# A change to a kernel

A Trainium2 kernel in Tile for eight cores. Each change is traced through the code before it is run; then its result is given, and at the end why.

## The inputs

From the reference program:

~~~python
kernel_name = 'mk_xattn_ffn_d1_seqx_r2_d0a17a'
~~~

The reference program's inputs, by name, type and shape, before any split over the cores:

~~~text
x: bfloat16 [4, 1024, 1024]
ctx_2048: bfloat16 [4, 1024, 1024]
mask_Bx1xS2_ff0: bfloat16 [4, 1, 1024]
L0_ffn_router_w: bfloat16 [32, 1024]
L0_ffn_e_bias: bfloat16 [32]
L0_ffn_W_gate: bfloat16 [32, 1024, 512]
L0_ffn_W_up: bfloat16 [32, 1024, 512]
L0_ffn_W_down: bfloat16 [32, 512, 1024]
L0_ffn_shared_gate: bfloat16 [1024, 1024]
L0_ffn_shared_up: bfloat16 [1024, 1024]
L0_ffn_shared_down: bfloat16 [1024, 1024]
~~~

## The kernel

This version passes the check below. Lines that stand in the diff are not repeated here, as marked.

~~~python
import concourse.bass as bass
from concourse import mybir
from concourse.libnrt import PhysicalAddress, get_dma_mask_from_physical, logical_to_physical_core_id
A = mybir.ActivationFunctionType
ALU = mybir.AluOpType
AX = mybir.AxisListType
BF = mybir.dt.bfloat16
F32 = mybir.dt.float32
I32 = mybir.dt.int32
U32 = mybir.dt.uint32
ALL = ("core_a", "core_b", "hbm")
GROUPS = [list(range(8))]
CAP = 160
SPLIT = float(2**20 + 1)
ROUND16 = float(1.5 * 2**27)
SUBN = float(1.5 * 2**14)
def input_shard_spec():
    return {
        "x": (("core_a", "core_b"), "hbm", None),
        "ctx_2048": (("core_a", "core_b"), None, None),
        "mask_Bx1xS2_ff0": (("core_a", "core_b"), None, None),
        "L0_ffn_W_gate": (ALL, None, None),
        "L0_ffn_W_up": (ALL, None, None),
        "L0_ffn_W_down": (ALL, None, None),
        "L0_ffn_shared_gate": (ALL, None),
        "L0_ffn_shared_up": (ALL, None),
        "L0_ffn_shared_down": (ALL, None),
    }
def to_rank(arm, r):
    ph = logical_to_physical_core_id(arm.logical - arm.logical % 8 + r, arm.node_id_4, trn_type="TRN2")
    return PhysicalAddress.from_phys(ph, node_id=arm.node_id_4), get_dma_mask_from_physical(arm.pa.phys, ph)
def kernel(tc, ins, outs):
    nc = tc.nc
    out = outs[0].rearrange("b s d -> (b s) d")
    pid = nc.vector.partition_id()
    ag_x = nc.dram_tensor("ag_x", [4096, 1024], BF)
    y_all = nc.dram_tensor("y_all", [32 * CAP, 1024], BF)
    from contextlib import ExitStack
    with ExitStack() as ctx:
        cp = ctx.enter_context(tc.sbuf_pool(name="consts", bufs=1))
        G = ctx.enter_context(tc.sbuf_pool(name="G", bufs=1))
        P = ctx.enter_context(tc.psum_pool(name="P", bufs=1))
# ... lines 43 to 69 stand in the diff
            nc.sync.dma_start(out=sr[:], in_=ins[f"L0_ffn_shared_{nm}"][:, :])
            sraw.append(sr)
        rw = buf([32, 1024], BF, "rw", 62)
        nc.sync.dma_start(out=rw[:], in_=ins["L0_ffn_router_w"][:, :])
        eb_b = cp.tile([128, 32], BF, name="eb_b")
        nc.sync.dma_start(out=eb_b[:], in_=ins["L0_ffn_e_bias"].rearrange("(o e) -> o e", o=1).to_broadcast([128, 32]))
        ones_f = cp.tile([128, 128], F32, name="ones_f")
        nc.vector.memset(ones_f[:], 1.0)
        ident_f = cp.tile([128, 128], F32, name="ident_f")
        nc.gpsimd.affine_select(out=ident_f[:], in_=ones_f[:], pattern=[[-1, 128]], compare_op=ALU.is_equal, fill=0.0, base=0, channel_multiplier=1)
        ident = cp.tile([128, 128], BF, name="ident")
        nc.vector.tensor_copy(ident[:], ident_f[:])
        ones_b = cp.tile([128, 128], BF, name="ones_b")
        nc.vector.memset(ones_b[:], 1.0)
        tri = cp.tile([128, 128], BF, name="tri")
        nc.gpsimd.affine_select(out=tri[:], in_=ones_b[:], pattern=[[1, 128]], compare_op=ALU.is_gt, fill=0.0, base=0, channel_multiplier=-1)
# ... lines 86 to 100 stand in the diff
        nc.gpsimd.memset(scan0[:], 1.0)
        nc.gpsimd.memset(scan0[:, :, 0:1], 0.0)
        selj = cp.tile([40, 5, 128], BF, name="selj")
        selv = buf([40, 5, 128], F32, "selv", 144)
        nc.gpsimd.iota(selv[:].rearrange("r j (q s) -> r j q s", s=16), pattern=[[-8, 5], [-1, 8], [0, 16]], base=0, channel_multiplier=1, allow_small_or_imprecise_dtypes=True)
        nc.vector.tensor_scalar(selj[:], selv[:], 0.0, None, ALU.is_equal)
        blkv = cp.tile([40, 4, 16], F32, name="blkv")
        blkm = cp.tile([40, 2, 4, 16], F32, name="blkm")
        nc.gpsimd.iota(blkv[:], pattern=[[-10, 4], [0, 16]], base=0, channel_multiplier=1, allow_small_or_imprecise_dtypes=True)
        nc.vector.tensor_scalar(blkm[:, 0], blkv[:], 0.0, None, ALU.is_ge)
        blkm2 = cp.tile([40, 4, 16], F32, name="blkm2")
        nc.vector.tensor_scalar(blkm2[:], blkv[:], 9.0, None, ALU.is_le)
        nc.vector.tensor_tensor(blkm[:, 0], blkm[:, 0], blkm2[:], ALU.mult)
        nc.vector.tensor_scalar(blkm[:, 1], blkm[:, 0], 128.0, None, ALU.mult)
        bselv = cp.tile([128, 16], I32, name="bselv")
        nc.gpsimd.iota(bselv[:], pattern=[[-1, 16]], base=16, channel_multiplier=1, allow_small_or_imprecise_dtypes=True)
        nc.vector.tensor_scalar(bselv[:], bselv[:], 15, None, ALU.bitwise_and)
        bsel = cp.tile([128, 16], F32, name="bsel")
        nc.vector.tensor_scalar(bsel[:], bselv[:], 0.0, None, ALU.is_equal)
        sx = cp.tile([128, 4], F32, name="sx")
        vx = cp.tile([128, 4], F32, name="vx")
        nm1 = cp.tile([128, 4], F32, name="nm1")
        xmx = cp.tile([128, 4], F32, name="xmx")
        xmn = cp.tile([128, 4], F32, name="xmn")
        for t in range(4):
            jk = buf([128, 1024], BF, "jk1", 148, 2)
            nc.scalar.activation(jk[:], xt[:, t], A.Identity, accum_out=sx[:, t:t + 1])
        for u in range(0, 4, 2):
            for op, dst in ((ALU.max, xmx), (ALU.min, xmn)):
                m1 = buf([128, 2, 512], BF, "m1", 152, 2)
                nc.vector.tensor_tensor(m1[:], xt[:, u:u + 2, 0:512], xt[:, u:u + 2, 512:1024], op)
                nc.vector.tensor_tensor(m1[:, :, 0:256], m1[:, :, 0:256], m1[:, :, 256:512], op)
                nc.vector.tensor_tensor(m1[:, :, 0:128], m1[:, :, 0:128], m1[:, :, 128:256], op)
                nc.vector.tensor_tensor(m1[:, :, 0:64], m1[:, :, 0:64], m1[:, :, 64:128], op)
                nc.vector.tensor_reduce(dst[:, u:u + 2], m1[:, :, 0:64], AX.X, op)
            nc.vector.tensor_scalar(nm1[:, u:u + 2], sx[:, u:u + 2], -1.0 / 1024, None, ALU.mult)
        for t in range(4):
# ... lines 138 to 152 stand in the diff
        dmn = cp.tile([128, 4], F32, name="dmn")
        nc.vector.tensor_tensor(dmx[:], xmx[:], nm1[:], ALU.add)
        nc.vector.scalar_tensor_tensor(dmn[:], xmn[:], -1.0, nm1[:], ALU.mult, ALU.subtract)
# ... lines 156 to 166 stand in the diff
        for i in range(3):
            tp = tpp()
# ... lines 169 to 182 stand in the diff
        nc.tensor.transpose(pmT[:], pmx[:], ident_f[:])
        gm = cp.tile([2, 1], F32, name="gm")
        nc.vector.tensor_reduce(gm[:], pmT[:], AX.X, ALU.max)
        gdiag = cp.tile([2, 2], F32, name="gdiag")
        nc.vector.tensor_scalar(gdiag[:], ident_f[0:2, 0:2], gm[:, 0:1], None, ALU.mult)
        gb = misc([128, 2])
# ... lines 189 to 266 stand in the diff
        rs = cp.tile([128, 4], F32, name="rs")
        nb = cp.tile([128, 4], F32, name="nb")
# ... lines 269 to 278 stand in the diff
            nc.vector.tensor_scalar(rs[:, c], var[:, c], 1.0 / 1024, 1e-5, ALU.mult, ALU.add)
            nc.gpsimd.tensor_tensor(rs[:, c], rs[:, c], mhalf[:, c], ALU.pow)
# ... lines 281 to 287 stand in the diff
                send_x(t)
            tp = tpp()
            for k in range(8):
                nc.tensor.transpose(tp[:, k * 128:(k + 1) * 128], x1n[:, t, k * 128:(k + 1) * 128], ident[:])
            nc.scalar.copy(x1nT[:, :, t * 128:(t + 1) * 128], tp[:].rearrange("p (k c) -> p k c", k=8))
            tp = tpp()
            for k in range(8):
                nc.tensor.transpose(tp[:, k * 128:(k + 1) * 128], lo[:, k * 128:(k + 1) * 128], ident[:])
            loT = buf([128, 8, 128], BF, "loT", 160, 2)
            nc.vector.tensor_copy(loT[:].rearrange("p k c -> p (k c)"), tp[:])
            pl = misc([128, 32])
            for k in range(8):
                nc.tensor.matmul(pl[:], x1nT[:, k, t * 128:(t + 1) * 128], rwT[:, k], start=(k == 0), stop=False)
            for k in range(8):
                nc.tensor.matmul(pl[:], loT[:, k], rwT[:, k], start=False, stop=(k == 7))
            nc.vector.tensor_copy(lg[:, t], pl[:])
        hS = buf([128, 8, 512], BF, "hS", 136)
        def swiglu(dst, pg, pu, n):
# ... lines 306 to 318 stand in the diff
        sc = cp.tile([128, 4, 32], F32, name="sc")
        V.tensor_tensor(sc[:], score[:], eb_b[:].unsqueeze(1).to_broadcast([128, 4, 32]), ALU.add)
        s4 = sc[:].rearrange("p t (g j) -> p t g j", j=4)
        tmp = [cp.tile([128, 4, 8], F32, name=f"gt{i}") for i in range(4)]
        V.tensor_tensor(tmp[0][:], s4[:, :, :, 0], s4[:, :, :, 1], ALU.max)
        V.tensor_tensor(tmp[1][:], s4[:, :, :, 0], s4[:, :, :, 1], ALU.min)
        V.tensor_tensor(tmp[2][:], s4[:, :, :, 2], s4[:, :, :, 3], ALU.max)
        V.tensor_tensor(tmp[3][:], s4[:, :, :, 2], s4[:, :, :, 3], ALU.min)
        V.tensor_tensor(tmp[1][:], tmp[1][:], tmp[3][:], ALU.max)
        V.tensor_tensor(tmp[3][:], tmp[0][:], tmp[2][:], ALU.min)
        V.tensor_tensor(tmp[1][:], tmp[1][:], tmp[3][:], ALU.max)
        V.tensor_tensor(tmp[0][:], tmp[0][:], tmp[2][:], ALU.max)
        gsc = cp.tile([128, 4, 8], F32, name="gsc")
        V.tensor_tensor(gsc[:], tmp[0][:], tmp[1][:], ALU.add)
        m8 = cp.tile([128, 4, 8], F32, name="m8")
        i8 = cp.tile([128, 4, 8], U32, name="i8")
        for t in range(4):
            V.max(m8[:, t], gsc[:, t])
            V.max_index(i8[:, t], m8[:, t], gsc[:, t])
        i8f = cp.tile([128, 4, 8], F32, name="i8f")
        V.tensor_copy(i8f[:], i8[:])
        gm3 = cp.tile([128, 4, 3, 8], F32, name="gm3")
        V.tensor_tensor(gm3[:], iota32[:, 0:8].unsqueeze(1).unsqueeze(1).to_broadcast([128, 4, 3, 8]),
                        i8f[:, :, 0:3].unsqueeze(3).to_broadcast([128, 4, 3, 8]), ALU.is_equal)
        gmask = cp.tile([128, 4, 8], F32, name="gmask")
        V.tensor_reduce(gmask[:], gm3[:].rearrange("p t k g -> p t g k"), AX.X, ALU.add)
        mk = cp.tile([128, 4, 32], F32, name="mk")
        V.tensor_tensor(mk[:].rearrange("p t (g j) -> p t g j", j=4), s4, gmask[:].unsqueeze(3).to_broadcast([128, 4, 8, 4]), ALU.mult)
        for t in range(4):
            V.max(m8[:, t], mk[:, t])
            V.max_index(i8[:, t], m8[:, t], mk[:, t])
        V.tensor_copy(i8f[:], i8[:])
        oh = cp.tile([128, 4, 4, 32], F32, name="oh")
        V.tensor_tensor(oh[:], iota32[:].unsqueeze(1).unsqueeze(1).to_broadcast([128, 4, 4, 32]),
                        i8f[:, :, 0:4].unsqueeze(3).to_broadcast([128, 4, 4, 32]), ALU.is_equal)
# ... lines 354 to 369 stand in the diff
        po = misc([128, 128])
        nc.tensor.matmul(po[:], tri[:], so[:].rearrange("p e t -> p (e t)"), start=True, stop=False)
        nc.tensor.matmul(po[:], ones_b[:], cso[:].rearrange("p e t -> p (e t)"), start=False, stop=True)
        pe = cp.tile([128, 4, 32], F32, name="pe")
        V.tensor_scalar(pe[:], so[:], -4096.0, 4096.0 - 7.5, ALU.mult, ALU.add)
        V.tensor_tensor(pe[:], pe[:], po[:].rearrange("p (e t) -> p e t", e=4), ALU.add)
        pa = cp.tile([128, 32, 4], BF, name="pa")
# ... lines 377 to 394 stand in the diff
        with nc.allow_low_precision(reason="integers below 128"):
            V.tensor_reduce(idb[:], idm[:].rearrange("p w e b -> p w b e"), AX.X, ALU.add)
        idp = misc([128, 5, 16])
        for j in range(5):
            nc.tensor.matmul(idp[:, j], selj[:, j], idb[:, 0], start=True, stop=False)
# ... lines 400 to 424 stand in the diff
            hE = cp.tile([128, 4, CAP], BF, name="hE", tag="hE", bufs=2)
            es = slice(e * CAP, (e + 1) * CAP)
            for mm in range(2):
                pg, pu = acc(), acc()
                for w, pt in ((wg, pg), (wu, pu)):
# ... lines 430 to 436 stand in the diff
                for h in range(2):
                    py = acc()
                    for m in range(4):
# ... lines 440 to 446 stand in the diff
                ohx = buf([128, 4, 4, 32], F32, "ohx", 60)
                V.tensor_tensor(ohx[:], oh[:], score[:].unsqueeze(2).to_broadcast([128, 4, 4, 32]), ALU.mult)
                tw = cp.tile([128, 4, 4], F32, name="tw")
                V.tensor_reduce(tw[:], ohx[:], AX.X, ALU.add)
                tws = cp.tile([128, 4], F32, name="tws")
                V.tensor_reduce(tws[:], tw[:], AX.X, ALU.add)
                V.tensor_scalar(tws[:], tws[:], 1e-20, None, ALU.add)
                V.reciprocal(tws[:], tws[:])
                V.tensor_tensor(tw[:], tw[:], tws[:].unsqueeze(2).to_broadcast([128, 4, 4]), ALU.mult)
                sel_p = buf([128, 32, 32], BF, "sel_p", 162)
                nc.gpsimd.tensor_copy(sel_p[:].rearrange("p e (r t) -> p e r t", t=4), sel_ret)
                csf = buf([128, 32, 32], BF, "csf", 62)
                V.tensor_tensor_scan(csf[:].rearrange("p e t -> p (e t)"), scan0[:].rearrange("p e t -> p (e t)"), sel_p[:].rearrange("p e t -> p (e t)"), 0.0, ALU.mult, ALU.add)
                exo = cp.tile([128, 4, 32], BF, name="exo")
                V.tensor_tensor(exo[:].rearrange("p t e -> p e t"), csf[:, :, bass.ds(pid * 4, 4)], sel[:].rearrange("p t e -> p e t"), ALU.subtract)
                pp = misc([128, 128])
                nc.tensor.matmul(pp[:], tri[:], sel[:].rearrange("p t e -> p (t e)"), start=True, stop=False)
                nc.tensor.matmul(pp[:], ones_b[:], exo[:].rearrange("p t e -> p (t e)"), start=False, stop=True)
                slx = cp.tile([128, 4, 32], F32, name="slx")
                V.tensor_copy(slx[:].rearrange("p t e -> p (t e)"), pp[:])
                ov = cp.tile([128, 4, 32], F32, name="ov")
                V.tensor_scalar(ov[:], slx[:], float(CAP), 100000.0, ALU.is_ge, ALU.mult)
                V.tensor_tensor(slx[:], slx[:], eoff[:].unsqueeze(1).to_broadcast([128, 4, 32]), ALU.add)
                V.tensor_tensor(slx[:], slx[:], ov[:], ALU.add)
                V.tensor_tensor(ohx[:], oh[:], slx[:].unsqueeze(2).to_broadcast([128, 4, 4, 32]), ALU.mult)
                slot = cp.tile([128, 4, 4], F32, name="slot")
                V.tensor_reduce(slot[:], ohx[:], AX.X, ALU.add)
                vld = cp.tile([128, 4, 4], F32, name="vld")
                V.tensor_scalar(vld[:], slot[:], 50000.0, None, ALU.is_lt)
                V.tensor_tensor(slot[:], slot[:], vld[:], ALU.mult)
                V.tensor_scalar(vld[:], vld[:], 2.5, None, ALU.mult)
                V.tensor_tensor(tw[:], tw[:], vld[:], ALU.mult)
                sloti = cp.tile([128, 16], I32, name="sloti")
                V.tensor_copy(sloti[:], slot[:].rearrange("p t k -> p (t k)"))
        for t in range(4):
# ... lines 482 to 488 stand in the diff
            cc.wait_inc(cc.sems[7 + e], inc_y[e], acquire=[y_all[:, :]])
        cc_cm.__exit__(None, None, None)
# ... lines 491 to 507 stand in the diff
                    dg = cp.tile([128, 128], BF, name="dg", tag="dg", bufs=4)
                    V.tensor_scalar(dg[:], ident[:], tw[:, t, k:k + 1], None, ALU.mult)
                    for h in range(2):
                        nc.tensor.matmul(pc[h][:], dg[:], yts[t * 4 + k][:, h * 512:(h + 1) * 512], start=(k == 0), stop=(k == 3))
# ... lines 512 to 522 stand in the diff
~~~

## The check

Each version is built for the chip and then run in the instruction-level simulator with its race detector on. The run must end, and the outputs must be finite and agree with the reference within bounds. A version can fail by a data race, a semaphore race, a deadlock, NaN or inf, wrong values, a read of memory that it has not written, or a refusal by the build. The simulator fills memory that was never written with NaN and refuses most reads of bytes that still belong to an earlier tile. Tile gives a tile its slot at its first write; tiles of one tag take their slots in the order in which the code first writes them, while other ready work may be reordered; a deadlock over slots is found when the kernel is built.

## Change 1, to the kernel above

~~~diff
--- before.py
+++ after.py
@@ -43,27 +43,33 @@
         KB = 1024
         def buf(shape, dt, name, kb, bufs=1):
             return G.tile(shape, dt, name=name, tag=name, offset=int(kb * KB), bufs=bufs)
-        def acc():
-            return P.tile([128, 512], F32, name="acc", tag="acc", bufs=4)
+        def acc(shape=(128, 512)):
+            return P.tile(list(shape), F32, name="acc", tag="acc", bufs=6)
         def tpp():
             return P.tile([128, 1024], BF, name="tpp", tag="tpp", bufs=2)
-        def misc(shape, dt=F32):
-            return P.tile(shape, dt, name="misc", tag="misc", bufs=2)
-        sT = buf([128, 8, 3, 8, 128], BF, "sT", 0)
+        misc = acc
+        sTu = buf([128, 8, 2, 8, 128], BF, "sTu", 0)
+        sTd = buf([128, 8, 8, 128], BF, "sTd", 32)
         x1nT = buf([128, 8, 512], BF, "x1nT", 48)
         x1n = buf([128, 4, 1024], BF, "x1n", 56)
         x1 = cp.tile([128, 4, 1024], F32, name="x1")
         ct = buf([128, 8, 1024], BF, "ct", 112)
         xt = buf([128, 4, 1024], BF, "xt", 128)
         xqT = buf([128, 8, 512], BF, "xqT", 136)
+        pid4 = cp.tile([128, 4], F32, name="pid4")
+        nc.vector.memset(x1[:, 0, 0:32], 0.0)
+        nc.vector.tensor_copy(pid4[:], x1[:, 0, bass.ds(pid * 4, 4)])
         xin = ins["x"][0].rearrange("(t p) d -> p t d", p=128)
         for t in range(0, 4, 2):
             nc.sync.dma_start(out=xt[:, t:t + 2], in_=xin[:, t:t + 2])
+        half = nc.sync.partition_id() % 2
+        co = buf([128, 4, 1024], BF, "co", 156)
+        nc.sync.dma_start(out=co[:], in_=ins["ctx_2048"][0, bass.ds(half * 512, 512)].rearrange("(k p) n -> p k n", p=128))
+        bias_t = buf([128, 1024], BF, "bias_t", 60)
+        nc.sync.dma_start(out=bias_t[:], in_=ins["mask_Bx1xS2_ff0"][0, 0:1, :].to_broadcast([128, 1024]))
         cin = ins["ctx_2048"][0].rearrange("(k p) n -> p k n", p=128)
         for k in range(0, 8, 2):
             nc.sync.dma_start(out=ct[:, k:k + 2], in_=cin[:, k:k + 2])
-        bias_t = buf([128, 1024], BF, "bias_t", 60)
-        nc.sync.dma_start(out=bias_t[:], in_=ins["mask_Bx1xS2_ff0"][0, 0:1, :].to_broadcast([128, 1024]))
         sraw = []
         for i, nm in enumerate(("gate", "up", "down")):
             sr = buf([128, 1024], BF, f"sraw{i}", 48 + 2 * i)
@@ -86,15 +92,17 @@
         iota32 = cp.tile([128, 32], F32, name="iota32")
         nc.gpsimd.iota(iota32[:], pattern=[[1, 32]], base=0, channel_multiplier=0, allow_small_or_imprecise_dtypes=True)
         eoff = cp.tile([128, 32], F32, name="eoff")
-        nc.gpsimd.iota(eoff[:], pattern=[[CAP, 32]], base=0, channel_multiplier=0, allow_small_or_imprecise_dtypes=True)
+        nc.gpsimd.iota(eoff[:], pattern=[[CAP, 8], [8 * CAP, 4]], base=0, channel_multiplier=0, allow_small_or_imprecise_dtypes=True)
         tok_p = cp.tile([128, 1], F32, name="tok_p")
         nc.gpsimd.iota(tok_p[:], pattern=[[0, 1]], base=0, channel_multiplier=1, allow_small_or_imprecise_dtypes=True)
         mhalf = cp.tile([128, 4], F32, name="mhalf")
         nc.vector.memset(mhalf[:], -0.5)
         iol = cp.tile([128, 16], BF, name="iol")
         nc.vector.tensor_scalar(iol[:], iota32[:, 0:16], 7.5, None, ALU.subtract)
+        iot = cp.tile([128, 32], F32, name="iot")
+        nc.gpsimd.iota(iot[:], pattern=[[1, 8], [8, 4]], base=0, channel_multiplier=0, allow_small_or_imprecise_dtypes=True)
         iob = cp.tile([128, 32], BF, name="iob")
-        nc.vector.tensor_copy(iob[:], iota32[:])
+        nc.vector.tensor_copy(iob[:], iot[:])
         io16 = cp.tile([128, 10], BF, name="io16")
         nc.vector.tensor_scalar(io16[:], iota32[:, 0:10], 16.0, None, ALU.mult)
         scan0 = cp.tile([128, 32, 32], BF, name="scan0")
@@ -138,15 +146,18 @@
             jk = buf([128, 1024], BF, "jk1", 148, 2)
             nc.scalar.activation(jk[:], xt[:, t], A.Square, bias=nm1[:, t:t + 1], accum_out=vx[:, t:t + 1])
         pm = cp.tile([128, 2], F32, name="pm")
-        half = (pid % 2) * 4
-        cm = buf([128, 4, 1024], BF, "cm", 156)
-        nc.vector.tensor_scalar(cm[:].bitcast(mybir.dt.uint16), ct[:, bass.ds(half, 4)].bitcast(mybir.dt.uint16), 0x7FFF, None, ALU.bitwise_and)
-        nc.vector.tensor_tensor(cm[:, 0:2], cm[:, 0:2], cm[:, 2:4], ALU.max)
-        nc.vector.tensor_tensor(cm[:, 0], cm[:, 0], cm[:, 1], ALU.max)
-        nc.vector.tensor_tensor(cm[:, 0, 0:512], cm[:, 0, 0:512], cm[:, 0, 512:1024], ALU.max)
-        nc.vector.tensor_tensor(cm[:, 0, 0:256], cm[:, 0, 0:256], cm[:, 0, 256:512], ALU.max)
-        nc.vector.tensor_reduce(pm[:, 1:2], cm[:, 0, 0:256], AX.X, ALU.max)
+        cu = co[:].bitcast(mybir.dt.uint16)
+        nc.vector.tensor_scalar(cu, cu, 0x7FFF, None, ALU.bitwise_and)
+        nc.vector.tensor_tensor(co[:, 0:2], co[:, 0:2], co[:, 2:4], ALU.max)
+        nc.vector.tensor_tensor(co[:, 0], co[:, 0], co[:, 1], ALU.max)
+        nc.vector.tensor_tensor(co[:, 0, 0:512], co[:, 0, 0:512], co[:, 0, 512:1024], ALU.max)
+        nc.vector.tensor_tensor(co[:, 0, 0:256], co[:, 0, 0:256], co[:, 0, 256:512], ALU.max)
+        nc.vector.tensor_reduce(pm[:, 1:2], co[:, 0, 0:256], AX.X, ALU.max)
+        for t in range(2):
+            nc.gpsimd.tensor_tensor(x1[:, t], xt[:, t], bias_t[:], ALU.add)
         rstd = cp.tile([128, 4], F32, name="rstd")
+        r448 = cp.tile([128, 4], F32, name="r448")
+        rm448 = cp.tile([128, 4], F32, name="rm448")
         nc.vector.tensor_scalar(rstd[:], vx[:], 1.0 / 1024, 1e-5, ALU.mult, ALU.add)
         nc.gpsimd.tensor_tensor(rstd[:], rstd[:], mhalf[:], ALU.pow)
         dmx = cp.tile([128, 4], F32, name="dmx")
@@ -156,11 +167,13 @@
         nc.vector.tensor_tensor(dmx[:], dmx[:], dmn[:], ALU.max)
         nc.vector.tensor_tensor(dmx[:], dmx[:], rstd[:], ALU.mult)
         nc.vector.tensor_reduce(pm[:, 0:1], dmx[:], AX.X, ALU.max)
+        nc.vector.tensor_scalar(r448[:], rstd[:], 448.0, None, ALU.mult)
+        nc.vector.tensor_tensor(rm448[:], r448[:], nm1[:], ALU.mult)
         pm_all = cp.tile([128, 8, 2], F32, name="pm_all")
         sel = cp.tile([128, 4, 32], BF, name="sel")
         sel_all = cp.tile([128, 8, 128], BF, name="sel_all")
         sTs = buf([128, 3, 8, 128], BF, "sTs", 54)
-        cc_cm = tc.collective(replica_groups=GROUPS, sems=11, shared_outs=[pm_all[:], sT[:], sel_all[:], ag_x[:, :], y_all[:, :]])
+        cc_cm = tc.collective(replica_groups=GROUPS, sems=12, shared_outs=[pm_all[:], sTu[:], sTd[:], sel_all[:], ag_x[:, :], y_all[:, :]])
         cc = cc_cm.__enter__()
         inc = cc.remote_dma_broadcast_einops(pm_all[:], pm[:], remote_sem=cc.sems[0], repeat="R p f -> S p R f")
         cc.wait_inc(cc.sems[0], inc, acquire=[pm_all[:]])
@@ -169,14 +182,16 @@
             for k in range(8):
                 nc.tensor.transpose(tp[:, k * 128:(k + 1) * 128], sraw[i][:, k * 128:(k + 1) * 128], ident[:])
             nc.scalar.copy(sTs[:, i].rearrange("p k c -> p (k c)"), tp[:])
-        inc_s = cc.remote_dma_broadcast_einops(sT[:], sTs[:], remote_sem=cc.sems[1], repeat="R p w k f -> S p R w k f")
+        inc_s = cc.remote_dma_broadcast_einops(sTu[:], sTs[:, 0:2], remote_sem=cc.sems[1], repeat="R p w k f -> S p R w k f")
+        inc_d = cc.remote_dma_broadcast_einops(sTd[:], sTs[:, 2], remote_sem=cc.sems[11], repeat="R p k f -> S p R k f")
         rwT = cp.tile([128, 8, 32], BF, name="rwT")
         tp = tpp()
         for k in range(8):
             nc.tensor.transpose(tp[:, k * 32:(k + 1) * 32], rw[:, k * 128:(k + 1) * 128], ident[0:32, 0:32])
         nc.scalar.copy(rwT[:].rearrange("p k e -> p (k e)"), tp[:, 0:256])
-        for t in range(4):
-            nc.vector.tensor_tensor(x1[:, t], xt[:, t], bias_t[:], ALU.add)
+        nc.vector.tensor_copy(x1[0:1, 2:4, 0], rstd[0:1, 0:2])
+        for t in range(2, 4):
+            nc.gpsimd.tensor_tensor(x1[:, t], xt[:, t], bias_t[:], ALU.add)
         pmx = cp.tile([128, 2], F32, name="pmx")
         nc.vector.tensor_reduce(pmx[:], pm_all[:].rearrange("p r f -> p f r"), AX.X, ALU.max)
         pmT = misc([2, 128])
@@ -189,78 +204,85 @@
         nc.tensor.matmul(gb[:], ones_f[0:2, :], gdiag[:], start=True, stop=True)
         amax = cp.tile([128, 2], F32, name="amax")
         nc.vector.tensor_scalar(amax[:], gb[:], 1e-12, None, ALU.max)
+        rec = cp.tile([128, 2], F32, name="rec")
+        nc.vector.reciprocal(rec[:], amax[:])
+        xs = cp.tile([128, 4], F32, name="xs")
+        nc.vector.tensor_scalar(xs[:], r448[:], rec[:, 0:1], None, ALU.mult)
+        xb = cp.tile([128, 4], F32, name="xb")
+        nc.vector.tensor_scalar(xb[:], rm448[:], rec[:, 0:1], None, ALU.mult)
         scl = cp.tile([128, 2], F32, name="scl")
-        nc.vector.reciprocal(scl[:], amax[:])
-        q0 = cp.tile([128, 2], F32, name="q0")
-        nc.vector.tensor_scalar(q0[:], scl[:], 448.0, None, ALU.mult)
-        qd = cp.tile([128, 2], F32, name="qd")
-        nc.vector.scalar_tensor_tensor(qd[:], q0[:], 4097.0, q0[:], ALU.mult, ALU.subtract)
-        qh = cp.tile([128, 2], F32, name="qh")
-        nc.vector.scalar_tensor_tensor(qh[:], q0[:], 4097.0, qd[:], ALU.mult, ALU.subtract)
-        ql = cp.tile([128, 2], F32, name="ql")
-        nc.vector.tensor_tensor(ql[:], q0[:], qh[:], ALU.subtract)
-        nc.vector.tensor_tensor(qh[:], qh[:], amax[:], ALU.mult)
-        nc.vector.tensor_scalar(qh[:], qh[:], -1.0, 448.0, ALU.mult, ALU.add)
-        nc.vector.tensor_tensor(ql[:], ql[:], amax[:], ALU.mult)
-        nc.vector.tensor_tensor(qh[:], qh[:], ql[:], ALU.subtract)
-        nc.vector.tensor_tensor(qh[:], qh[:], scl[:], ALU.mult)
-        nc.vector.tensor_tensor(scl[:], q0[:], qh[:], ALU.add)
+        nc.vector.tensor_scalar(scl[:], rec[:], 448.0, None, ALU.mult)
+        am, q0 = amax[:, 1:2], scl[:, 1:2]
+        qh = cp.tile([128, 1], F32, name="qh")
+        nc.vector.tensor_scalar(qh[:].bitcast(U32), q0.bitcast(U32), 0xFFFFF000, None, ALU.bitwise_and)
+        ql = cp.tile([128, 1], F32, name="ql")
+        nc.vector.tensor_tensor(ql[:], q0, qh[:], ALU.subtract)
+        c448 = cp.tile([128, 1], F32, name="c448")
+        nc.vector.memset(c448[:], 448.0)
+        nc.vector.scalar_tensor_tensor(qh[:], qh[:], am, c448[:], ALU.mult, ALU.subtract)
+        nc.vector.scalar_tensor_tensor(qh[:], ql[:], am, qh[:], ALU.mult, ALU.add)
+        nrec = cp.tile([128, 1], F32, name="nrec")
+        nc.vector.tensor_scalar(nrec[:], rec[:, 1:2], -1.0, None, ALU.mult)
+        cscl = cp.tile([128, 1], F32, name="cscl")
+        nc.vector.scalar_tensor_tensor(cscl[:], qh[:], nrec[:], q0, ALU.mult, ALU.add)
         dq = cp.tile([128, 1], F32, name="dq")
         nc.vector.tensor_tensor(dq[:], amax[:, 0:1], amax[:, 1:2], ALU.mult)
         nc.vector.tensor_scalar(dq[:], dq[:], 1.0 / (448.0 * 448.0), None, ALU.mult)
-        xs = cp.tile([128, 4], F32, name="xs")
-        nc.vector.tensor_scalar(xs[:], rstd[:], scl[:, 0:1], None, ALU.mult)
-        xb = cp.tile([128, 4], F32, name="xb")
-        nc.vector.tensor_tensor(xb[:], xs[:], nm1[:], ALU.mult)
         NM = ("gate", "up", "down")
-        def load_w(e, kb, parts=(0, 1, 2), gate=None):
+        def load_w(e, kb, parts=(0, 1, 2), gate=None, eng=nc.sync):
             for i in parts:
                 w = buf([128, 4, 1024] if i == 2 else [128, 8, 512], BF, f"w{i}{e}", kb + 8 * i)
                 if gate is not None:
-                    nc.gpsimd.tensor_copy(w[0:1, 0, 0:1], gate)
-                nc.sync.dma_start(out=w[:], in_=ins[f"L0_ffn_W_{NM[i]}"][e].rearrange("(k p) i -> p k i", p=128))
+                    nc.vector.tensor_copy(w[0:1, 0, 0:1], gate)
+                eng.dma_start(out=w[:], in_=ins[f"L0_ffn_W_{NM[i]}"][e].rearrange("(k p) i -> p k i", p=128))
                 ws[e].append(w)
         ws = [[] for _ in range(4)]
         load_w(0, 64, gate=pm_all[0:1, 0, 0:1])
-        load_w(1, 88, (0, 1), gate=pm_all[0:1, 0, 0:1])
-        nq = [0]
-        def quant(dst, src, scale, bias):
-            n = 512
-            pool = nq[0] % 3 == 2
-            nq[0] += 1
-            q = buf([128, n], F32, "q32", 148, 4)
-            nc.scalar.activation(q[:], src, A.Identity, bias=bias, scale=scale)
+        def quant(dst, src, scale, bias, pool):
+            n = 1024
             if pool:
-                c = buf([128, n], F32, "c32", 108, 2)
+                q = buf([128, n], F32, "qp32", 88, 2)
+                nc.scalar.activation(q[:], src, A.Identity, bias=bias, scale=scale)
+                c = buf([128, n], F32, "c32", 96, 2)
                 nc.scalar.activation(c[:], q[:], A.Identity, scale=SPLIT)
-                d = buf([128, n], F32, "dp32", 156, 2)
-                nc.gpsimd.tensor_tensor(d[:], c[:], q[:], ALU.subtract)
-                nc.gpsimd.tensor_tensor(dst, c[:], d[:], ALU.subtract)
-                nc.gpsimd.tensor_scalar(dst, dst, SUBN, SUBN, ALU.add, ALU.subtract)
+                nc.gpsimd.tensor_tensor(q[:], c[:], q[:], ALU.subtract)
+                nc.gpsimd.tensor_tensor(dst, c[:], q[:], ALU.subtract)
             else:
+                q = buf([128, n], F32, "q32", 148, 3)
+                nc.scalar.activation(q[:], src, A.Identity, bias=bias, scale=scale)
                 d = buf([128, n], F32, "d32", 104, 2)
                 nc.vector.scalar_tensor_tensor(d[:], q[:], SPLIT, q[:], ALU.mult, ALU.subtract)
                 nc.vector.scalar_tensor_tensor(dst, q[:], SPLIT, d[:], ALU.mult, ALU.subtract)
-                nc.vector.tensor_scalar(dst, dst, SUBN, SUBN, ALU.add, ALU.subtract)
-        for t in range(4):
+            nc.vector.tensor_scalar(dst, dst, SUBN, SUBN, ALU.add, ALU.subtract)
+        for t in (3, 0, 1, 2):
             xq = buf([128, 1024], BF, "xq", 144, 2)
-            for h in range(2):
-                quant(xq[:, h * 512:(h + 1) * 512], xt[:, t, h * 512:(h + 1) * 512], xs[:, t:t + 1], xb[:, t:t + 1])
+            quant(xq[:], xt[:, t], xs[:, t:t + 1], xb[:, t:t + 1], t == 3)
             tp = tpp()
             for k in range(8):
                 nc.tensor.transpose(tp[:, k * 128:(k + 1) * 128], xq[:, k * 128:(k + 1) * 128], ident[:])
             nc.scalar.copy(xqT[:, :, t * 128:(t + 1) * 128], tp[:].rearrange("p (k c) -> p k c", k=8))
         sums = cp.tile([128, 4, 2], F32, name="sums")
+        H = [slice(0, 512), slice(512, 1024)]
+        def add_res(t, h, ps):
+            nc.vector.scalar_tensor_tensor(x1[:, t, H[h]], ps[:], dq[:], x1[:, t, H[h]], ALU.mult, ALU.add, accum_out=sums[:, t, h:h + 1])
+        ps = [[acc() for h in range(2)] for t in range(3)]
+        qo, mo = [2, 0, 1, 5, 3, 4, 7, 6], [0, 2, 1, 3, 5, 4, 7, 6]
+        for i in range(10):
+            if i < 8:
+                quant(ct[:, qo[i]], ct[:, qo[i]], cscl[:], 0.0, qo[i] in (2, 5, 7))
+            if i < 2:
+                continue
+            k = mo[i - 2]
+            for t in range(3):
+                for h in range(2):
+                    nc.tensor.matmul(ps[t][h][:], xqT[:, k, t * 128:(t + 1) * 128], ct[:, k, H[h]], start=(i == 2), stop=(i == 9))
         for h in range(2):
-            hs = slice(h * 512, (h + 1) * 512)
-            ps = [acc() for _ in range(4)]
-            for k in range(8):
-                quant(ct[:, k, hs], ct[:, k, hs], scl[:, 1:2], 0.0)
-                for t in range(4):
-                    nc.tensor.matmul(ps[t][:], xqT[:, k, t * 128:(t + 1) * 128], ct[:, k, hs], start=(k == 0), stop=(k == 7))
-            for t in range(4):
-                nc.vector.scalar_tensor_tensor(x1[:, t, hs], ps[t][:], dq[:], x1[:, t, hs], ALU.mult, ALU.add, accum_out=sums[:, t, h:h + 1])
-        load_w(1, 88, (2,))
+            ps.append([acc()] if h == 0 else ps.pop() + [acc()])
+            for k in range(8):
+                nc.tensor.matmul(ps[3][h][:], xqT[:, k, 384:512], ct[:, k, H[h]], start=(k == 0), stop=(k == 7))
+        cc.wait_inc(cc.sems[1], inc_s, acquire=[sTu[:]])
+        cc.wait_inc(cc.sems[11], inc_d, acquire=[sTd[:]])
+        load_w(1, 88)
         lg = cp.tile([128, 4, 32], F32, name="lg")
         nmean = cp.tile([128, 4], F32, name="nmean")
         var = cp.tile([128, 4], F32, name="var")
@@ -269,10 +291,12 @@
         inc_x = [0] * 4
         def send_x(t):
             inc_x[t] = cc.remote_dma_broadcast_einops(
-                ag_x[:, :].rearrange("(r t p) d -> p t r d", r=8, t=4)[:, t], x1n[:, t],
+                ag_x[:, :].rearrange("(t r p) d -> p t r d", r=8, t=4)[:, t], x1n[:, t],
                 remote_sem=cc.sems[2 + t], repeat="R p d -> S p R d")
         for t in range(4):
             c = slice(t, t + 1)
+            for h in range(2):
+                add_res(t, h, ps[t][h])
             nc.vector.tensor_scalar(nmean[:, c], sums[:, t, 0:1], sums[:, t, 1:2], -1.0 / 1024, ALU.add, ALU.mult)
             jk = buf([128, 1024], BF, "jk2", 144, 2)
             nc.scalar.activation(jk[:], x1[:, t], A.Square, bias=nmean[:, c], scale=1.0, accum_out=var[:, c])
@@ -281,7 +305,7 @@
             nc.vector.tensor_scalar(nb[:, c], nmean[:, c], rs[:, c], None, ALU.mult)
             nc.scalar.activation(x1n[:, t], x1[:, t], A.Identity, bias=nb[:, c], scale=rs[:, c])
             f = buf([128, 1024], F32, "fx", 148, 2)
-            nc.vector.tensor_scalar(f[:], x1[:, t], nmean[:, c], rs[:, c], ALU.add, ALU.mult)
+            nc.gpsimd.tensor_scalar(f[:], x1[:, t], nmean[:, c], rs[:, c], ALU.add, ALU.mult)
             lo = buf([128, 1024], BF, "lo", 156, 2)
             nc.vector.tensor_tensor(lo[:], f[:], x1n[:, t], ALU.subtract)
             if t < 2:
@@ -306,13 +330,13 @@
             sg = cp.tile([128, 512], F32, name="sg", tag="sg", bufs=2)
             nc.scalar.activation(sg[:, 0:n], pg, A.Silu)
             nc.vector.tensor_tensor(dst, sg[:, 0:n], pu, ALU.mult)
-        def shared_up(m):
-            pg, pu = acc(), acc()
-            for k in range(8):
-                nc.tensor.matmul(pg[:], sT[:, m, 0, k], x1nT[:, k], start=(k == 0), stop=(k == 7))
-            for k in range(8):
-                nc.tensor.matmul(pu[:], sT[:, m, 1, k], x1nT[:, k], start=(k == 0), stop=(k == 7))
-            swiglu(hS[:, m], pg[:], pu[:], 512)
+        def shared_up(m, u):
+            us = slice(u * 256, (u + 1) * 256)
+            pg = acc()
+            for w in range(2):
+                for k in range(8):
+                    nc.tensor.matmul(pg[:, w * 256:(w + 1) * 256], sTu[:, m, w, k], x1nT[:, k, us], start=(k == 0), stop=(k == 7))
+            swiglu(hS[:, m, us], pg[:, 0:256], pg[:, 256:512], 256)
         V = nc.vector
         score = cp.tile([128, 4, 32], F32, name="score")
         nc.scalar.activation(score[:], lg[:], A.Sigmoid)
@@ -354,16 +378,14 @@
         with nc.allow_low_precision(reason="0/1 counts"):
             V.tensor_reduce(sel[:], oh[:].rearrange("p t k e -> p t e k"), AX.X, ALU.add)
         inc = cc.remote_dma_broadcast_einops(sel_all[:], sel[:].rearrange("p t e -> p (t e)"), remote_sem=cc.sems[6], repeat="R p f -> S p R f")
-        cc.wait_inc(cc.sems[1], inc_s, acquire=[sT[:]])
-        for m in range(3):
-            shared_up(m)
+        for m in range(8):
+            shared_up(m, 0)
         send_x(2)
         send_x(3)
         cc.wait_inc(cc.sems[6], inc, acquire=[sel_all[:]])
         sel_ret = sel_all[:].rearrange("p r (t e) -> p e r t", e=32)
         so = cp.tile([128, 4, 32], BF, name="so")
         V.tensor_copy(so[:].rearrange("p e (r t) -> p e r t", t=4), sel_ret[:, bass.ds(pid * 4, 4)])
-        load_w(2, 112, gate=sel_all[0:1, 0, 0:1])
         cso = cp.tile([128, 4, 32], BF, name="cso")
         V.tensor_tensor_scan(cso[:].rearrange("p e t -> p (e t)"), scan0[:, 0:4].rearrange("p e t -> p (e t)"), so[:].rearrange("p e t -> p (e t)"), 0.0, ALU.mult, ALU.add)
         V.tensor_tensor(cso[:], cso[:], so[:], ALU.subtract)
@@ -377,18 +399,20 @@
         V.tensor_scalar(pa[:].rearrange("p t e -> p e t"), pe[:], ROUND16, ROUND16, ALU.add, ALU.subtract)
         pb = cp.tile([128, 32, 4], BF, name="pb")
         V.tensor_tensor(pb[:].rearrange("p t e -> p e t"), pe[:], pa[:].rearrange("p t e -> p e t"), ALU.subtract)
-        olo = buf([128, 32, 2, 64], BF, "olo", 154)
-        V.tensor_tensor(olo[:, :, 0].rearrange("p t (e b) -> p t e b", b=16), pb[:].unsqueeze(3).to_broadcast([128, 32, 4, 16]),
+        ohi = buf([128, 2, 32, 4, 10], BF, "ohi", 144)
+        V.tensor_tensor(ohi[:, 0], pa[:].unsqueeze(3).to_broadcast([128, 32, 4, 10]),
+                        io16[:].unsqueeze(1).unsqueeze(1).to_broadcast([128, 32, 4, 10]), ALU.is_equal)
+        nc.gpsimd.tensor_tensor(ohi[:, 1].rearrange("p t e a -> p t (e a)"), ohi[:, 0].rearrange("p t e a -> p t (e a)"), iob[:].unsqueeze(2).to_broadcast([128, 32, 40]), ALU.mult)
+        olo = buf([128, 2, 32, 64], BF, "olo", 154)
+        V.tensor_tensor(olo[:, 1].rearrange("p t (e b) -> p t e b", b=16), pb[:].unsqueeze(3).to_broadcast([128, 32, 4, 16]),
                         iol[:].unsqueeze(1).unsqueeze(1).to_broadcast([128, 32, 4, 16]), ALU.is_equal)
-        ohi = buf([128, 32, 4, 10], BF, "ohi", 162)
-        V.tensor_tensor(ohi[:], pa[:].unsqueeze(3).to_broadcast([128, 32, 4, 10]),
-                        io16[:].unsqueeze(1).unsqueeze(1).to_broadcast([128, 32, 4, 10]), ALU.is_equal)
-        V.tensor_tensor(olo[:, :, 1], olo[:, :, 0], iob[:].unsqueeze(2).to_broadcast([128, 32, 64]), ALU.mult)
-        V.tensor_scalar(olo[:, :, 0], olo[:, :, 0], tok_p[:], None, ALU.mult)
-        shared_up(3)
+        V.tensor_scalar(olo[:, 0], olo[:, 1], tok_p[:], None, ALU.mult)
+        for m in range(3):
+            shared_up(m, 1)
         ids = misc([40, 2, 64])
-        for t in range(32):
-            nc.tensor.matmul(ids[:].rearrange("p w f -> p (w f)"), ohi[:, t].rearrange("p e a -> p (e a)"), olo[:, t].rearrange("p w f -> p (w f)"), start=(t == 0), stop=(t == 31))
+        for w in (1, 0):
+            for t in range(32):
+                nc.tensor.matmul(ids[:, w], ohi[:, w, t].rearrange("p e a -> p (e a)"), olo[:, w, t], start=(t == 0), stop=(t == 31))
         idm = cp.tile([40, 2, 4, 16], F32, name="idm")
         V.tensor_tensor(idm[:], ids[:].rearrange("p w (e b) -> p w e b", b=16), blkm[:], ALU.mult)
         idb = cp.tile([40, 2, 16], BF, name="idb")
@@ -400,25 +424,31 @@
             nc.tensor.matmul(idp[:, j], selj[:, j], idb[:, 1], start=False, stop=True)
         idx = cp.tile([128, 5, 16], F32, name="idx")
         V.tensor_tensor(idx[:], idp[:], bsel[:].unsqueeze(1).to_broadcast([128, 5, 16]), ALU.mult)
-        idxf = cp.tile([128, 5], F32, name="idxf")
-        V.tensor_reduce(idxf[:], idx[:], AX.X, ALU.add)
         idxi = cp.tile([128, 5], I32, name="idxi")
-        V.tensor_copy(idxi[:], idxf[:])
+        with nc.allow_low_precision(reason="integers"):
+            V.tensor_reduce(idxi[:], idx[:], AX.X, ALU.add)
         for t in range(4):
             cc.wait_inc(cc.sems[2 + t], inc_x[t], acquire=[ag_x[:, :]])
-        shared_up(4)
-        shared_up(5)
-        XpT = buf([128, 8, 640], BF, "XpT", 144)
+        for m in range(3, 6):
+            shared_up(m, 1)
+        XpT = [buf([128, 8, CAP], BF, f"XpT{e}", 144 + 2.5 * e) for e in range(4)]
         for j in range(5):
             xp = buf([128, 1024], BF, "xp", 56, 4)
             nc.gpsimd.indirect_dma_start(out=xp[:], out_offset=None, in_=ag_x[:, :], in_offset=bass.IndirectOffsetOnAxis(ap=idxi[:, j:j + 1], axis=0))
             tp = tpp()
             for k in range(8):
                 nc.tensor.transpose(tp[:, k * 128:(k + 1) * 128], xp[:, k * 128:(k + 1) * 128], ident[:])
-            nc.any.tensor_copy(XpT[:, :, j * 128:(j + 1) * 128], tp[:].rearrange("p (k c) -> p k c", k=8))
+            tv = tp[:].rearrange("p (k c) -> p k c", k=8)
+            a = j * 128
+            while a < (j + 1) * 128:
+                e = a // CAP
+                b = min((j + 1) * 128, (e + 1) * CAP)
+                nc.any.tensor_copy(XpT[e][:, :, a - e * CAP:b - e * CAP], tv[:, :, a - j * 128:b - j * 128])
+                a = b
             if j == 1:
-                shared_up(6)
-                shared_up(7)
+                shared_up(6, 1)
+                shared_up(7, 1)
+        load_w(2, 112, gate=xp[0:1, 0:1])
         inc_y = [0] * 4
         for e in range(4):
             wg, wu, wd = ws[e]
@@ -430,7 +460,7 @@
                     for m2 in range(2):
                         m = mm * 2 + m2
                         for k in range(8):
-                            nc.tensor.matmul(pt[:, m2 * CAP:(m2 + 1) * CAP], w[:, k, m * 128:(m + 1) * 128], XpT[:, k, es], start=(k == 0), stop=(k == 7))
+                            nc.tensor.matmul(pt[:, m2 * CAP:(m2 + 1) * CAP], w[:, k, m * 128:(m + 1) * 128], XpT[e][:, k], start=(k == 0), stop=(k == 7))
                 swiglu(hE[:, mm * 2:mm * 2 + 2].rearrange("p m s -> p (m s)"), pg[:, 0:2 * CAP], pu[:, 0:2 * CAP], 2 * CAP)
             Y = buf([80, 2, 1024], BF, "Y", 154, 2)
             for l in range(2):
@@ -440,7 +470,7 @@
                         nc.tensor.matmul(py[0:80, :], hE[:, m, l * 80:(l + 1) * 80], wd[:, m, h * 512:(h + 1) * 512], start=(m == 0), stop=(m == 3))
                     nc.any.tensor_copy(Y[:, l, h * 512:(h + 1) * 512], py[0:80, :])
             inc_y[e] = cc.remote_dma_broadcast_einops(
-                y_all[:, :].rearrange("(r e l h) d -> h e r l d", r=8, e=4, l=2)[:, e], Y[:],
+                y_all[:, :].rearrange("(e r l h) d -> h e r l d", r=8, e=4, l=2)[:, e], Y[:],
                 remote_sem=cc.sems[7 + e], repeat="R h l d -> S h R l d")
             if e == 0:
                 load_w(3, 64)
@@ -482,7 +512,7 @@
             for h in range(2):
                 pd = acc()
                 for k in range(8):
-                    nc.tensor.matmul(pd[:], hS[:, k, t * 128:(t + 1) * 128], sT[:, 4 * h:4 * h + 4, 2, k], start=(k == 0), stop=(k == 7))
+                    nc.tensor.matmul(pd[:], hS[:, k, t * 128:(t + 1) * 128], sTd[:, 4 * h:4 * h + 4, k], start=(k == 0), stop=(k == 7))
                 hs = slice(h * 512, (h + 1) * 512)
                 nc.vector.tensor_tensor(x1[:, t, hs], x1[:, t, hs], pd[:], ALU.add)
         for e in range(4):
@@ -491,17 +521,17 @@
         yts = []
         def gather_y(t):
             for k in range(4):
-                yt = buf([128, 1024], BF, f"yt{t}{k}", 88 + (t * 4 + k) * 2)
+                yt = buf([128, 1024], BF, f"yt{t}{k}", 104 + (t * 4 + k) * 2)
                 nc.gpsimd.indirect_dma_start(out=yt[:], out_offset=None, in_=y_all[:, :],
                                              in_offset=bass.IndirectOffsetOnAxis(ap=sloti[:, t * 4 + k:t * 4 + k + 1], axis=0))
                 yts.append(yt)
         gather_y(0)
         gather_y(1)
-        fin = buf([128, 4, 1024], BF, "fin", 120)
-        evs = [buf([128, 8, 1024], BF, f"ev{t}", t * 16) for t in range(4)]
+        gather_y(2)
+        gather_y(3)
+        fin = buf([128, 4, 1024], BF, "fin", 144)
+        evs = [buf([128, 8, 1024], BF, f"ev{t}", (0, 16, 48, 88)[t]) for t in range(4)]
         with tc.collective(replica_groups=GROUPS, sems=4, shared_outs=[e[:] for e in evs]) as c2:
-            gather_y(2)
-            gather_y(3)
             for t in range(4):
                 pc = [acc(), acc()]
                 for k in range(4):
@@ -512,11 +542,12 @@
                 for h in range(2):
                     hs = slice(h * 512, (h + 1) * 512)
                     V.tensor_tensor(fin[:, t, hs], x1[:, t, hs], pc[h][:], ALU.add)
-                for arm in tc.SwitchCoreId([mybir.EngineType.Pool], n=256):
-                    r = arm.logical % 8
-                    pa0, mask = to_rank(arm, 0)
+            for arm in tc.SwitchCoreId([mybir.EngineType.Pool, mybir.EngineType.SP], n=256):
+                r = arm.logical % 8
+                pa0, mask = to_rank(arm, 0)
+                for t in range(4):
                     c2.remote_dma(evs[t][:, r, :], fin[:, t, :], remote_sem=c2.sems[t], pid=pa0.pnc, routing_id=pa0.rid, dma_engine_mask=mask)
                     if r == 0:
                         tot = sum(bin(get_dma_mask_from_physical(to_rank(arm, q)[0].phys, arm.pa.phys)).count("1") for q in range(8))
                         c2.wait_inc(c2.sems[t], tot, acquire=[evs[t][:]])
-                        nc.gpsimd.dma_start(out=out.rearrange("(r t p) d -> p t r d", r=8, t=4)[:, t], in_=evs[t][:])
+                        nc.sync.dma_start(out=out.rearrange("(r t p) d -> p t r d", r=8, t=4)[:, t], in_=evs[t][:])
~~~

### Trace

1. The diff, hunk by hunk.
 - Pools: `acc` gets `bufs=6` and a shape, and `misc = acc`. `sT` splits into `sTu` (0 KiB) and `sTd` (32 KiB). New `pid4`, and `co` at 156, loaded from `ctx_2048`.
 - Constants: `eoff` and `iob` (through `iot`) take a transposed order.
 - Amax: `co` replaces `cm`; x1 residual moves to Pool; `r448`, `rm448` added.
 - Collective: 12 semaphores, a second broadcast on `sems[11]`.
 - Scale arithmetic, `load_w` gating, `quant` at 1024 columns, the attention matmul order with `ps`, `qo`, `mo`.
 - Norm loop: `add_res` moves in; `f` goes to Pool; `ag_x` layout is `(t r p)`.
 - `shared_up(m, u)` by token half; `ohi`/`olo` layout; `ids` in two groups; `idxi` direct.
 - `XpT` per expert; `load_w(2)` moves; `y_all` layout is `(e r l h)`.
 - Tail: `yts`, `fin`, `evs` move; one switch over Pool and SP.

2. PSUM space. `acc` is 128 × 512 fp32, 2 KiB, one bank, six slots; `tpp` is 1024 bf16, 2 KiB, two slots. That is eight banks, the whole of PSUM as the Trainium skill's PSUM page gives it. The old 4+2+2 was also eight. Calls such as `misc([40, 2, 64])` fit `acc(shape)`, and all are F32. Closed.

3. Does holding six accumulators deadlock? `ps = [[acc() for h in range(2)] for t in range(3)]` takes all six slots, first written at i=2. The gb and pmT tiles were read earlier and are free. `ps[3][0]` is first written before the code line of `add_res(0, 0)`, the reader that frees `ps[0][0]`. That reader needs `ps[0][0]`, `dq` and `x1[:, 0]`, none of which depends on `ps[3]`, so it is ready work on VectorE and can go ahead. `ps[3][0]` and `ps[3][1]` take the two slots of t=0.
 Then `pl` of t=0 needs a slot, which comes from `add_res(1, 0)`, written in the next trip but depending on nothing from t=0. The same holds for t=2 and t=3: `ps[2]` is freed by its adds, and `ps[3]` was already given slots. No cycle, since blocked first writes wait on readers that are ready without them.

4. Is each `ct` row quantised before its matmul? Quant order is 2,0,1,5,3,4,7,6. At i=2, rows 2,0,1 are written and k=0 is used. At i=5, row 4 joins and k=3 is used (written at i=4). At i=6 k=5 (written at i=3), at i=8 k=7, at i=9 k=6 (written at i=7). `start=(i == 2)` and `stop=(i == 9)` bracket the eight. For h=1 `ps.pop() + [acc()]` restores a two-entry list. Closed by the order of `mo`.

5. SBUF offsets in KiB. `qp32` 88–96, `c32` 96–104, `d32` 104–112, `ct` 112–128, `xt` 128–136, `xqT` 136–144, `xq` 144–148, `q32` 148–160. `co` 156–164 is last read by the `pm[:, 1:2]` reduce, before `q32`. `load_w(1, 88)` covers 88–112 and follows all quants. `ohi` is 2·32·4·10·2 = 5120 B, 144–149; `olo` is 8192 B, 154–162; `XpT[e]` is 8·160·2 = 2560 B, 144–154 in all, against `Y` from 154. Tail: `yts` 104–136, `fin` 144–152, `evs` 0–32, 48–64, 88–104, while `sTd` 32–48 and `w3` 64–88 are left alone. The overlaps are between tiles whose uses precede in code.

6. Broadcasts. `sTu` is p,R,w,k,f, as `S p R w k f`; `sTd` is p,R,k,f, as `S p R k f`, from `sTs[:, 2]`. `sems[11]` is legal with `sems=12`, and `sems[7 + e]` ends at 10, so no sharing. Both waits with acquire precede `shared_up` and the `sTd` matmuls. Closed.

7. Row order. `ag_x` as `(t r p)` puts a token at 128·(8t + r) + p. Column r·4+t of `iot` is r + 8t, from pattern `[[1, 8], [8, 4]]`. For r=3, t=2: 19, and the row block is 2·8+3 = 19. `y_all` as `(e r l h)` gives e·8·CAP + r·CAP + slot; `eoff` at r·4+e is r·CAP + e·8·CAP. Agreement. A remaining doubt is that the output of `iota` is a flat `[128, 32]` under a two-dim pattern; counts are both 32, and the Trainium skill does not say more.

8. Token ids. `ohi[:, 1]` carries `iob` and `olo[:, 1]` is the plain one-hot, so `ids[:, 1]` is the block; `ohi[:, 0]` is plain and `olo[:, 0]` carries `tok_p`. `blkm[:, 1]` multiplies by 128. The w=1 group finishes all 32 matmuls before w=0 starts in the same bank. The PSUM page says a `first_mm` clears bits and not data, and TensorE matmuls run in program order, so the finished group keeps its values. `shared_up` with its two 256-column groups closes the same way.

9. Scale numerics. `qh` keeps 12 significant bits of `q0` and `ql` the rest; the context amax comes from bf16, 8 bits, so both products are exact in fp32. `qh*am - 448`, plus `ql*am`, times `-rec`, plus `q0` is the corrected quotient, as before. `0xFFFFF000` has 20 significant bits, so an fp32 immediate would hold it too. For x the correction is dropped: an ulp-sized change, which could flip only values beside a rounding boundary. In `quant`, Pool's `c - (c - q)` in place equals the old form.

10. Shared up coverage. u=0 runs m=0..7; u=1 runs 0–2, 3–5, then 6 and 7. All of `hS` is written before `pd`. `XpT`: j=1 splits at 160 into 128–160 for e=0 and 160–256 for e=1; j=4 ends at 640. Each column is written once.

11. New operands. Pool reads `xt`, `bias_t`, `x1`, `ohi`, `iob`, all SBUF; none in PSUM. `pid4` reads `x1[:, 0, 0:32]`, at most columns 28–31, after the memset. `co` rows from `half * 512` match the old four k-blocks. `w[0:1, 0, 0:1]` and `xp[0:1, 0:1]` are both `[1, 1]`. The int32 reduce stands under `allow_low_precision`.

12. Tail. Each arm sends all four t; only r=0 waits, per `c2.sems[t]`, with `acquire=[evs[t][:]]`, and then SP stores. All sends of other ranks are independent of rank 0's waits, so no cycle. The store's order behind the Pool wait rests on the tracked access of `evs[t]`; both engines are named in the switch.

13. Weighing. No certain fault stands. The riskiest new access is the first write of `ps[3][0]` with all six slots held; it closes with `add_res(t, h, ps[t][h])`, whose inputs need nothing from it. Lesser doubts are the flat `iota` output and the SP store in the switch. The forecast is a pass.

Verdict before the run: it passes the check (chance of passing: 76 in 100).

### Result

The version passed the check.

## Why change 1 passed

A near version read memory that it had not written, or went out of bounds:

~~~text
concourse.bass_interp.WorkerFailure: Worker process crashed during simulation: 1 (exit code 1), 5 (exit code 1), 6 (exit code 1), 8 (exit code 1)
Worker 1 raised ValueError: Out of bounds access - some indices were bigger than the bounds check: 4095. The first is 4097 as a uint32, in I-1217.
(The other workers' errors are in this exception's `raised`, and on stderr.)
~~~

From that version to this one (the hunks that bear on the fault; 12 others are left out):

~~~diff
--- before.py
+++ after.py
@@ -403,5 +413,5 @@
         for w in (1, 0):
             for t in range(32):
-                nc.tensor.matmul(ids[:, w], ohi[:, w, t].rearrange("p e a -> p (e a)"), olo[:, 1 - w, t], start=(t == 0), stop=(t == 31))
+                nc.tensor.matmul(ids[:, w], ohi[:, w, t].rearrange("p e a -> p (e a)"), olo[:, w, t], start=(t == 0), stop=(t == 31))
         idm = cp.tile([40, 2, 4, 16], F32, name="idm")
         V.tensor_tensor(idm[:], ids[:].rearrange("p w (e b) -> p w e b", b=16), blkm[:], ALU.mult)
~~~

The place that broke in the near version is the pairing of one-hots that builds the gather indices. `ohi[:, 0]` is a plain match and `ohi[:, 1]` is multiplied by the block number `iob`; `olo[:, 1]` is the plain match and `olo[:, 0]` is multiplied by `tok_p`. The passing line pairs a half that carries a factor with a plain half: `nc.tensor.matmul(ids[:, w], ohi[:, w, t]..., olo[:, w, t], ...)`. Slot w=1 then sums the block and slot w=0 the token's row within it. `blkm[:, 1]` supplies the factor 128, so `idxi` is 128·block + row, at most 128·31 + 127 = 4095.

The near version read `olo[:, 1 - w, t]`. Slot w=1 became block·row and slot w=0 a plain count of 1, so the index was 1 + 128·block·row. The message reports the first bad index as 4097 = 1 + 128·32 against a bound of 4095: exactly that form, with block·row = 32. The message does not name the instruction's source line, but the indirect read of `ag_x`, with 4096 rows, fits.

The rule comes from the code: one product must hold only the block, the other only the row. The 12 other differing hunks are not printed here and were not run apart; the printed line alone accounts for the value in the message.

On a chip. No chip run of this version is shown, and a pass in the simulator leaves that open.

The trace in hindsight. The forecast was right. Step 8 decided it: it names which half of each one-hot carries a factor and so closes the pairing that the near version crossed; step 7 closes the row order that the index needs. Step 12 is false in "The store's order behind the Pool wait": `c2.wait_inc` without `block_collective=True` executes nothing on Pool; the store itself, which reads `evs[t]`, waits for the count through `acquire`. The result settles, for the simulator, the open doubts on the flat `iota` output and the SP store inside the switch; that the slots of `acc` suffice was settled when the kernel was built. Step 13 ranks the `acc` slots as riskiest, a choice the near run does not bear out.

To carry over. When an index is built from two products of one-hots and the layout of the halves is changed, write out which factor each half carries and compute one index from the pairing in the matmul line against the table's row count.
